# A change to a kernel

A Trainium2 kernel in Tile for eight cores. Each change is traced through the code before it is run; then its result is given, and at the end why.

## The inputs

From the reference program:

~~~python
kernel_name = 'mk_xattn_ffn_d2_seqx_r8_82fae3'
~~~

The reference program's inputs, by name, type and shape, before any split over the cores:

~~~text
x: bfloat16 [64, 128, 128]
ctx_1024: bfloat16 [64, 120, 128]
L0_xattn_W: bfloat16 [128, 128]
L0_xattn_b: bfloat16 [128]
L0_ffn_gate_w: bfloat16 [128, 8]
L0_ffn_sh_gate: bfloat16 [128, 256]
L0_ffn_sh_up: bfloat16 [128, 256]
L0_ffn_sh_down: bfloat16 [256, 128]
L0_ffn_rt_gate: bfloat16 [8, 128, 256]
L0_ffn_rt_up: bfloat16 [8, 128, 256]
L0_ffn_rt_down: bfloat16 [8, 256, 128]
L1_xattn_Wq: bfloat16 [128, 128]
L1_xattn_bq: bfloat16 [128]
L1_xattn_Wk: bfloat16 [128, 128]
L1_xattn_bk: bfloat16 [128]
L1_xattn_Wv: bfloat16 [128, 128]
L1_xattn_bv: bfloat16 [128]
L1_ffn_W_in: bfloat16 [2040, 128]
L1_ffn_b_in: bfloat16 [2040]
L1_ffn_W_out: bfloat16 [128, 2040]
~~~

## The kernel

This version passes the check below.

~~~python
import numpy as np
from concourse import mybir
from concourse.libnrt import PhysicalAddress, get_dma_mask_from_physical, logical_to_physical_core_id
N_GROUPS = 2
GT = 4
M = 120
BIG = 2.0**30
def input_shard_spec():
    s = (("core_a", "core_b", "hbm"), None, None)
    return {"x": s, "ctx_1024": s}
def _tree_tables():
    inner = np.zeros((128, 128), np.float32)
    leaf = np.zeros((128, 128), np.float32)
    for n in range(255):
        col = inner[:, n] if n < 127 else leaf[:, n - 127]
        k, rights = n, 0
        while k:
            up, right = (k - 1) // 2, (k - 1) % 2
            col[up] = BIG if right else -BIG
            rights += right
            k = up
        col[127] = -BIG * rights
    return inner, leaf
def kernel(tc, ins, outs):
    nc = tc.nc
    f32, bf16, fp16 = mybir.dt.float32, mybir.dt.bfloat16, mybir.dt.float16
    Act, Alu, AX = mybir.ActivationFunctionType, mybir.AluOpType, mybir.AxisListType
    out = outs[0]
    V, S, T, G = nc.vector, nc.scalar, nc.tensor, nc.gpsimd
    tree_i, tree_l = _tree_tables()
    sel = np.zeros((8, 8, 128), np.float32)
    for e in range(8):
        sel[e, e, :] = 1.0
    np_bf, np_h = mybir.dt.np(bf16), mybir.dt.np(fp16)
    eye = np.eye(128, dtype=np.float32)
    ident_dram = nc.inline_tensor(eye.astype(np_bf), name="ident")
    identh_dram = nc.inline_tensor(eye.astype(np_h), name="identh")
    tri_dram = nc.inline_tensor(np.concatenate([tree_i, tree_l], axis=1).astype(np_bf), name="tri")
    sel_dram = nc.inline_tensor(sel.reshape(8, 1024).astype(np_bf), name="sel")
    rank8 = np.tile(8.0 - np.arange(8, dtype=np.float32), (128, 4, 1))
    rank_dram = nc.inline_tensor(rank8.reshape(128, 32), name="rank8")
    import contextlib
    with contextlib.ExitStack() as stack:
        wp = stack.enter_context(tc.sbuf_pool(name="weights", bufs=1))
        sp = stack.enter_context(tc.sbuf_pool(name="work", bufs=2))
        pp = stack.enter_context(tc.psum_pool(name="psum", bufs=6))
        pa = stack.enter_context(tc.psum_pool(name="psum_acc", bufs=2))
        xin = [wp.tile([128, GT, 128], bf16, name=f"xin{g}") for g in range(2)]
        ctx = [wp.tile([M, GT, 132], bf16, name=f"ctx{g}") for g in range(2)]
        ident = wp.tile([128, 128], bf16, name="ident")
        idh = wp.tile([128, 128], fp16, name="idh")
        w0 = wp.tile([128, 128], bf16, name="w0")
        vecs = wp.tile([128, 3], bf16, name="vecs")
        wqkv = wp.tile([128, 3, 128], bf16, name="wqkv")
        bv = wp.tile([128, 128], bf16, name="bv")
        gw = wp.tile([128, 8], bf16, name="gw")
        sel_t = wp.tile([8, 1024], bf16, name="sel_t")
        tri = wp.tile([128, 256], bf16, name="tri")
        rank = wp.tile([128, 4, 8], f32, name="rank")
        shg = wp.tile([128, 256], bf16, name="shg")
        shu = wp.tile([128, 256], bf16, name="shu")
        shd = wp.tile([128, 2, 128], bf16, name="shd")
        rtg = wp.tile([128, 8, 256], bf16, name="rtg")
        rtu = wp.tile([128, 8, 256], bf16, name="rtu")
        rtd = wp.tile([128, 16, 128], bf16, name="rtd")
        win_i = wp.tile([128, 8, 128], bf16, name="win_i")
        win_l = wp.tile([128, 8, 128], bf16, name="win_l")
        wout = wp.tile([128, 2040], bf16, name="wout")
        bin8 = wp.tile([128, 256], bf16, name="bin8")
        G.memset(bin8[:], 0.0)
        def load(q, dst, src):
            q.dma_start(out=dst, in_=src)
        def load_x(q, g):
            src = ins["x"][4 * g : 4 * g + 4].rearrange("(q c) (k s) h -> (c k) q (s h)", c=2, s=2)
            load(q, xin[g][:].rearrange("p (q s) h -> p q (s h)", s=2), src)
        def load_ctx(q, g):
            load(q, ctx[g][:, :, 0:128], ins["ctx_1024"][4 * g : 4 * g + 4].rearrange("b m h -> m b h"))
        Q = nc.sync
        load_x(Q, 0)
        load_ctx(S, 0)
        load(Q, ident[:], ident_dram[:, :])
        load(S, w0[:], ins["L0_xattn_W"][:, :])
        load(Q, idh[:], identh_dram[:, :])
        load(Q, vecs[:, 0:1], ins["L0_xattn_b"].rearrange("(h o) -> h o", o=1))
        load_x(Q, 1)
        load_ctx(Q, 1)
        load(Q, gw[:], ins["L0_ffn_gate_w"][:, :])
        load(Q, rank[:], rank_dram[:, :].rearrange("p (a b) -> p a b", a=4))
        load(Q, sel_t[:], sel_dram[:, :])
        load(Q, shg[:], ins["L0_ffn_sh_gate"][:, :])
        load(Q, shu[:], ins["L0_ffn_sh_up"][:, :])
        load(Q, rtg[:], ins["L0_ffn_rt_gate"].rearrange("e h i -> h e i"))
        load(Q, rtu[:], ins["L0_ffn_rt_up"].rearrange("e h i -> h e i"))
        load(Q, shd[:], ins["L0_ffn_sh_down"].rearrange("(c i) h -> i c h", c=2))
        load(Q, rtd[:], ins["L0_ffn_rt_down"].rearrange("e (c i) h -> i (e c) h", c=2))
        for i, k in enumerate(("L1_xattn_bq", "L1_xattn_bk")):
            load(Q, vecs[:, i + 1 : i + 2], ins[k].rearrange("(h o) -> h o", o=1))
        for i, k in enumerate(("L1_xattn_Wq", "L1_xattn_Wk", "L1_xattn_Wv")):
            load(Q, wqkv[:, i, :], ins[k][:, :])
        load(Q, bv[:], ins["L1_xattn_bv"].rearrange("(o h) -> o h", o=1).broadcast_to([128, 128]))
        wv = ins["L1_ffn_W_in"].rearrange("(p n) d -> n p d", p=8)
        load(Q, win_i[0:127], wv[0:127])
        load(Q, win_l[:], wv[127:255])
        load(Q, wout[:], ins["L1_ffn_W_out"][:, :])
        load(Q, bin8[0:8, 0:255], ins["L1_ffn_b_in"].rearrange("(p n) -> p n", p=8))
        load(Q, tri[:], tri_dram[:, :])
        tri_i = tri[:, 0:128]
        tri_l = tri[:, 128:256]
        mhalf = wp.tile([128, GT], f32, name="mhalf")
        G.memset(mhalf[:], -0.5)
        for g in range(2):
            G.memset(ctx[g][:, :, 128:129], 1.0)
        def psum(dt=f32, n=512):
            return pp.tile([128, n], dt, name="ps")
        ctxT = [wp.tile([128, 4 * M], bf16, name=f"ctxT{g}") for g in range(2)]
        cwT = [wp.tile([128, 4 * M], fp16, name=f"cwT{g}") for g in range(2)]
        b0rep = wp.tile([128, 128], bf16, name="b0rep")
        bqrep = wp.tile([128, 128], fp16, name="bqrep")
        bk32 = wp.tile([128, 1], f32, name="bk32")
        wqT = wp.tile([128, 128], bf16, name="wqT")
        kpT = [wp.tile([128, 4 * M], fp16, name=f"kpT{g}") for g in range(2)]
        mT = [wp.tile([128, 4 * M], fp16, name=f"mT{g}") for g in range(2)]
        vp = [wp.tile([M, 4, 132], fp16, name=f"vp{g}") for g in range(2)]
        for g in range(2):
            G.memset(vp[g][:, :, 128:129], 1.0)
        def prep_l0(g):
            t = psum(bf16, 1024)
            for b in range(4):
                T.transpose(t[:, b * M : (b + 1) * M], ctx[g][:, b, 0:128], ident[0:M, 0:M])
            S.copy(out=ctxT[g][:], in_=t[:, 0 : 4 * M])
            if g == 0:
                V.tensor_copy(out=b0rep[:], in_=vecs[:, 0:1].broadcast_to([128, 128]))
            t = psum()
            T.matmul(t[:, 0 : 4 * M], w0[:], ctxT[g][:], start=True, stop=True)
            S.copy(out=cwT[g][:], in_=t[:, 0 : 4 * M])
        scale = float(1.0 / np.sqrt(np.float32(128.0)))
        def prep_l1(g):
            if g == 0:
                V.tensor_copy(out=bqrep[:], in_=vecs[:, 1:2].broadcast_to([128, 128]))
                V.tensor_copy(out=bk32[:], in_=vecs[:, 2:3])
                t = psum(bf16, 1024)
                T.transpose(t[:, 0:128], wqkv[:, 0, :], ident[:])
                S.copy(out=wqT[:], in_=t[:, 0:128])
            t = psum()
            T.matmul(t[:, 0 : 4 * M], wqkv[:, 1, :], ctxT[g][:], start=True, stop=True)
            V.tensor_scalar(out=kpT[g][:], in0=t[:, 0 : 4 * M], scalar1=bk32[:], scalar2=scale, op0=Alu.add, op1=Alu.mult)
            t = psum()
            T.matmul(t[:, 0 : 4 * M], wqT[:], kpT[g][:], start=True, stop=True)
            S.copy(out=mT[g][:], in_=t[:, 0 : 4 * M])
            t = psum()
            for j in range(4):
                T.matmul(t[0:M, j * 128 : j * 128 + 128], ctxT[g][:, j * M : (j + 1) * M], wqkv[:, 2, :], start=True, stop=True)
            V.tensor_tensor(
                out=vp[g][:, :, 0:128],
                in0=t[0:M, :].rearrange("p (a b) -> p a b", a=4),
                in1=bv[0:M, :].unsqueeze(1).broadcast_to([M, 4, 128]),
                op=Alu.add,
            )
        wiT = wp.tile([128, 8, 128], bf16, name="wiT")
        wlT = wp.tile([128, 8, 128], bf16, name="wlT")
        woTi = wp.tile([128, 8, 128], bf16, name="woTi")
        woTl = wp.tile([128, 8, 128], bf16, name="woTl")
        V.memset(wiT[:, :, 127:128], 0.0)
        G.memset(woTi[:], 0.0)
        thr = wp.tile([128, 8], f32, name="thr")
        bin_i = wp.tile([128, 8], f32, name="bin_i")
        bin_l = wp.tile([128, 8], f32, name="bin_l")
        def prep_tree():
            t = psum(bf16, 1024)
            for p in range(8):
                T.transpose(t[:, p * 128 : p * 128 + 127], win_i[0:127, p, :], ident[0:127, 0:127])
            V.tensor_copy(out=wiT[:, :, 0:127], in_=t[:].rearrange("p (a b) -> p a b", a=8)[:, :, 0:127])
            t = psum(bf16, 1024)
            for p in range(8):
                T.transpose(t[:, p * 128 : p * 128 + 128], win_l[:, p, :], ident[:])
            S.copy(out=wlT[:].rearrange("p a b -> p (a b)"), in_=t[:])
            t = psum(bf16, 1024)
            for p in range(8):
                T.transpose(t[0:127, p * 128 : p * 128 + 128], wout[:, p * 255 : p * 255 + 127], ident[:])
            V.tensor_copy(out=woTi[0:127].rearrange("p a b -> p (a b)"), in_=t[0:127])
            t = psum(bf16, 1024)
            for p in range(8):
                T.transpose(t[:, p * 128 : p * 128 + 128], wout[:, p * 255 + 127 : p * 255 + 255], ident[:])
            S.copy(out=woTl[:].rearrange("p a b -> p (a b)"), in_=t[:])
            t = psum(bf16, 1024)
            T.transpose(t[0:127, 0:128], bin8[:, 0:127], ident[:])
            T.transpose(t[:, 128:256], bin8[:, 127:255], ident[:])
            V.memset(thr[:], -1.0)
            V.memset(bin_i[:], 0.0)
            V.tensor_scalar(out=thr[0:127], in0=t[0:127, 0:8], scalar1=-1.0, scalar2=None, op0=Alu.mult)
            V.tensor_copy(out=bin_i[0:127], in_=t[0:127, 0:8])
            V.tensor_copy(out=bin_l[:], in_=t[:, 128:136])
        def layernorm(src):
            st = sp.tile([128, GT, 6], f32, name="st")
            mv = sp.tile([128, GT, 2], f32, name="mv")
            for j in range(GT):
                V.bn_stats(out=st[:, j, :], in_=src[j])
            for j in range(GT):
                V.bn_aggr(out=mv[:, j, :], in_=st[:, j, :])
            rs = sp.tile([128, GT], f32, name="rs")
            ve = sp.tile([128, GT], f32, name="ve")
            V.tensor_scalar_add(out=ve[:], in0=mv[:, :, 1], scalar1=1e-5)
            G.tensor_tensor(out=rs[:], in0=ve[:], in1=mhalf[:], op=Alu.pow)
            xn = sp.tile([128, GT, 128], fp16, name="xn")
            for j in range(GT):
                V.tensor_scalar(
                    out=xn[:, j, :], in0=src[j], scalar1=mv[:, j, 0:1], scalar2=rs[:, j : j + 1],
                    op0=Alu.subtract, op1=Alu.mult,
                )
            return xn
        def transposed(xn, name, by_batch=False):
            t = psum(fp16, 512)
            tv = t[:].rearrange("p (q c s k) -> p q c s k", q=2, c=2, s=2)
            for j in range(GT):
                o = tv[:, j // 2, :, j % 2, :] if by_batch else t[:, j * 128 : j * 128 + 128]
                T.transpose(o, xn[:, j, :], idh[:])
            xT = sp.tile([128, 512], fp16, name=name)
            S.copy(out=xT[:], in_=t[:])
            return xT
        def attention(g, src, keyT, biasT, repl, vals, name):
            xn = layernorm(src)
            xT = transposed(xn, "xT", by_batch=True)
            sc = psum()
            for j in range(GT):
                o = sc[:, j * 128 : j * 128 + M]
                T.matmul(o, xT[:, j * 128 : j * 128 + 128], keyT[g][:, j * M : (j + 1) * M], start=True, stop=False)
                T.matmul(o, repl[:], biasT[g][:, j * M : (j + 1) * M], start=False, stop=True)
            sc3 = sc[:].rearrange("p (a b) -> p a b", a=GT)
            mx = sp.tile([128, GT], f32, name="mx")
            V.tensor_reduce(out=mx[:], in_=sc3[:, :, 0:M], axis=AX.X, op=Alu.max, negate=True)
            pr = sp.tile([128, GT, 128], fp16, name="pr")
            for j in range(GT):
                S.activation(out=pr[:, j, 0:M], in_=sc3[:, j, 0:M], func=Act.Exp, bias=mx[:, j : j + 1])
            t = psum(fp16, 512)
            for j in range(GT):
                T.transpose(t[0:M, j * 128 : j * 128 + 128], pr[:, j, 0:M], idh[:])
            pT = sp.tile([M, 512], fp16, name="pT")
            S.copy(out=pT[:], in_=t[0:M, :])
            res = sp.tile([128, GT, 128], f32, name=name)
            ri = sp.tile([128, GT], f32, name="ri")
            for h in range(2):
                o = psum()
                for k in range(2):
                    for c in range(2):
                        j = 2 * h + c
                        T.matmul(
                            o[64 * c : 64 * c + 64, k * 256 : k * 256 + 129],
                            pT[:, j * 128 + k * 64 : j * 128 + k * 64 + 64], vals[g][:, j, 0:129], start=True, stop=True,
                        )
                o3 = o[:].rearrange("p (a b) -> p a b", a=2)
                V.reciprocal(out=ri[:, 2 * h : 2 * h + 2], in_=o3[:, :, 128])
                for k in range(2):
                    j = 2 * h + k
                    V.scalar_tensor_tensor(
                        out=res[:, j, :], in0=o3[:, k, 0:128], scalar=ri[:, j : j + 1], in1=src[j],
                        op0=Alu.mult, op1=Alu.add,
                    )
            return res
        def glu(gp, up, name):
            th = sp.tile([128, 512], fp16, name="th")
            S.activation(out=th[:], in_=gp[:], func=Act.Tanh, scale=0.5)
            a = sp.tile([128, 512], f32, name="ga")
            V.scalar_tensor_tensor(out=a[:], in0=th[:], scalar=1.0, in1=gp[:], op0=Alu.add, op1=Alu.mult)
            r = sp.tile([128, 512], bf16, name=name)
            V.scalar_tensor_tensor(out=r[:], in0=a[:], scalar=0.5, in1=up[:], op0=Alu.mult, op1=Alu.mult)
            return r
        def moe(g, x):
            xn = layernorm([x[:, j, :] for j in range(GT)])
            xT = transposed(xn, "xT")
            lg = psum()
            for j in range(GT):
                T.matmul(lg[:, 8 * j : 8 * j + 8], xT[:, j * 128 : j * 128 + 128], gw[:], start=True, stop=True)
            l3 = lg[:, 0:32].rearrange("p (a b) -> p a b", a=GT)
            top = sp.tile([128, GT], f32, name="top")
            V.tensor_reduce(out=top[:], in_=l3, axis=AX.X, op=Alu.max)
            eq = sp.tile([128, GT, 8], f32, name="eq")
            V.tensor_tensor(out=eq[:], in0=l3, in1=top[:].unsqueeze(2).broadcast_to([128, GT, 8]), op=Alu.is_ge)
            V.tensor_tensor(out=eq[:], in0=eq[:], in1=rank[:], op=Alu.mult)
            first = sp.tile([128, GT], f32, name="first")
            V.tensor_reduce(out=first[:], in_=eq[:], axis=AX.X, op=Alu.max)
            hot = sp.tile([128, GT, 8], bf16, name="hot")
            V.tensor_tensor(out=hot[:], in0=eq[:], in1=first[:].unsqueeze(2).broadcast_to([128, GT, 8]), op=Alu.is_equal)
            sg = sp.tile([128, GT], f32, name="sg")
            S.activation(out=sg[:], in_=top[:], func=Act.Tanh, scale=0.5)
            V.tensor_scalar(out=sg[:], in0=sg[:], scalar1=0.5, scalar2=0.5, op0=Alu.mult, op1=Alu.add)
            xs = sp.tile([128, GT, 128], fp16, name="xs")
            for j in range(GT):
                V.tensor_scalar(out=xs[:, j, :], in0=xn[:, j, :], scalar1=sg[:, j : j + 1], scalar2=None, op0=Alu.mult)
            xsT = transposed(xs, "xsT")
            t = psum(bf16, 1024)
            for j in range(GT):
                T.transpose(t[0:8, j * 128 : j * 128 + 128], hot[:, j, :], ident[:])
            hotT = sp.tile([8, 512], bf16, name="hotT")
            S.copy(out=hotT[:], in_=t[0:8, 0:512])
            mk = sp.tile([128, 8, 512], bf16, name="mk")
            xe = sp.tile([128, 8, 512], fp16, name="xe")
            for e in range(8):
                t = psum()
                T.matmul(t[:], sel_t[:, e * 128 : e * 128 + 128], hotT[:], start=True, stop=True)
                S.copy(out=mk[:, e, :], in_=t[:])
                (G if e % 4 == 3 else V).tensor_tensor(out=xe[:, e, :], in0=xsT[:], in1=mk[:, e, :], op=Alu.mult)
            acc = pa.tile([128, 512], f32, name="acc")
            def down(a, w, first, last):
                for j in range(GT):
                    T.matmul(
                        acc[:, j * 128 : j * 128 + 128], a[:, j * 128 : j * 128 + 128], w,
                        start=first and j == 0, stop=last, skip_group_check=True,
                    )
            for c in range(2):
                gp, up = psum(), psum()
                cs = slice(128 * c, 128 * c + 128)
                T.matmul(gp[:], shg[:, cs], xT[:], start=True, stop=True)
                T.matmul(up[:], shu[:, cs], xT[:], start=True, stop=True)
                a = glu(gp, up, "act")
                down(a, shd[:, c, :], c == 0, False)
            for c in range(2):
                gp, up = psum(), psum()
                cs = slice(128 * c, 128 * c + 128)
                for e in range(8):
                    T.matmul(gp[:], rtg[:, e, cs], xe[:, e, :], start=e == 0, stop=e == 7)
                for e in range(8):
                    T.matmul(up[:], rtu[:, e, cs], xe[:, e, :], start=e == 0, stop=e == 7)
                a = glu(gp, up, "act")
                for e in range(8):
                    ae = sp.tile([128, 512], bf16, name="ae")
                    (G if e % 4 == 3 else V).tensor_tensor(out=ae[:], in0=a[:], in1=mk[:, e, :], op=Alu.mult)
                    down(ae, rtd[:, 2 * e + c, :], False, c == 1 and e == 7)
            res = sp.tile([128, GT, 128], f32, name="x2")
            V.tensor_tensor(out=res[:].rearrange("p a b -> p (a b)"), in0=acc[:], in1=x[:].rearrange("p a b -> p (a b)"), op=Alu.add)
            return res
        def tree(g, x, dst):
            xn = layernorm([x[:, j, :] for j in range(GT)])
            xT = transposed(xn, "xT")
            acc = pa.tile([128, 512], f32, name="acc")
            for p in range(8):
                li, ll = psum(), psum()
                T.matmul(li[:], wiT[:, p, :], xT[:], start=True, stop=False, skip_group_check=True)
                T.matmul(ll[:], wlT[:, p, :], xT[:], start=True, stop=False)
                dec = sp.tile([128, 512], bf16, name="dec")
                V.tensor_scalar(out=dec[:], in0=li[:], scalar1=thr[:, p : p + 1], scalar2=None, op0=Alu.is_gt)
                T.matmul(li[:], tri_i, dec[:], start=False, stop=True, skip_group_check=True)
                T.matmul(ll[:], tri_l, dec[:], start=False, stop=True)
                ai = sp.tile([128, 512], bf16, name="ai")
                al = sp.tile([128, 512], bf16, name="al")
                S.activation(out=ai[:], in_=li[:], func=Act.Silu, bias=bin_i[:, p : p + 1])
                S.activation(out=al[:], in_=ll[:], func=Act.Silu, bias=bin_l[:, p : p + 1])
                for q, (a, w) in enumerate(((ai, woTi), (al, woTl))):
                    for j in range(GT):
                        T.matmul(
                            acc[:, j * 128 : j * 128 + 128], a[:, j * 128 : j * 128 + 128], w[:, p, :],
                            start=p == 0 and q == 0 and j == 0, stop=p == 7 and q == 1, skip_group_check=True,
                        )
            V.tensor_tensor(out=dst.rearrange("p a b -> p (a b)"), in0=acc[:], in1=x[:].rearrange("p a b -> p (a b)"), op=Alu.add)
        mine = [wp.tile([128, 4, 128], bf16, name=f"mine{g}") for g in range(2)]
        every = [wp.tile([128, 8, 512], bf16, name=f"every{g}") for g in range(2)]
        ov = out.rearrange("(r g q c) (k s) h -> g r (c k) q (s h)", r=8, g=2, q=2, s=2)
        def to_rank0(cc, g):
            ET = mybir.EngineType
            for arm in tc.SwitchCoreId([ET.Pool, ET.SP], n=256):
                rank = arm.logical % 8
                base = arm.logical - rank
                phys = [logical_to_physical_core_id(base + r, arm.node_id_4, trn_type="TRN2") for r in range(8)]
                masks = [get_dma_mask_from_physical(phys[r], phys[0]) for r in range(8)]
                if rank == 0:
                    nc.sync.dma_start(out=ov[g, 0], in_=mine[g][:].rearrange("p (q s) h -> p q (s h)", q=2))
                    cc.wait_entry_barrier(synchronizes=[every[g][:]])
                    cc.wait_inc(cc.sems[g], sum(m.bit_count() for m in masks[1:]), acquire=[every[g][:]])
                    for r in range(1, 8):
                        nc.sync.dma_start(out=ov[g, r], in_=every[g][:, r, :].rearrange("p (q n) -> p q n", q=2))
                else:
                    pa = PhysicalAddress.from_phys(phys[0], node_id=arm.node_id_4)
                    cc.remote_dma(
                        every[g][:, rank, :], mine[g][:].rearrange("p b h -> p (b h)"), remote_sem=cc.sems[g],
                        pid=pa.pnc, routing_id=pa.rid, dma_engine_mask=masks[rank],
                    )
        def att0(g):
            return attention(g, [xin[g][:, j, :] for j in range(GT)], cwT, ctxT, b0rep, ctx, "x1")
        def att1(g, x):
            return attention(g, [x[:, j, :] for j in range(GT)], mT, kpT, bqrep, vp, "x3")
        x1, x2, x3 = [None] * 2, [None] * 2, [None] * 2
        prep_l0(0)
        x1[0] = att0(0)
        prep_l0(1)
        x1[1] = att0(1)
        x2[0] = moe(0, x1[0])
        prep_l1(0)
        x3[0] = att1(0, x2[0])
        prep_l1(1)
        x2[1] = moe(1, x1[1])
        prep_tree()
        x3[1] = att1(1, x2[1])
        with tc.collective(replica_groups=[list(range(8))], shared_outs=[e[:] for e in every], sems=2) as cc:
            for g in range(2):
                tree(g, x3[g], mine[g][:])
                to_rank0(cc, g)
~~~

## The check

Each version is built for the chip and then run in the instruction-level simulator with its race detector on. The run must end, and the outputs must be finite and agree with the reference within bounds. A version can fail by a data race, a semaphore race, a deadlock, NaN or inf, wrong values, a read of memory that it has not written, or a refusal by the build. The simulator fills memory that was never written with NaN and refuses most reads of bytes that still belong to an earlier tile. Tile gives a tile its slot at its first write; tiles of one tag take their slots in the order in which the code first writes them, while other ready work may be reordered; a deadlock over slots is found when the kernel is built.

## Change 1, to the kernel above

~~~diff
--- before.py
+++ after.py
@@ -190,18 +190,21 @@
             V.tensor_scalar(out=thr[0:127], in0=t[0:127, 0:8], scalar1=-1.0, scalar2=None, op0=Alu.mult)
             V.tensor_copy(out=bin_i[0:127], in_=t[0:127, 0:8])
             V.tensor_copy(out=bin_l[:], in_=t[:, 128:136])
+        group = [0]
+        def tile(shape, dt, name):
+            return sp.tile(shape, dt, name=f"{name}_{group[0]}")
         def layernorm(src):
-            st = sp.tile([128, GT, 6], f32, name="st")
-            mv = sp.tile([128, GT, 2], f32, name="mv")
+            st = tile([128, GT, 6], f32, "st")
+            mv = tile([128, GT, 2], f32, "mv")
             for j in range(GT):
                 V.bn_stats(out=st[:, j, :], in_=src[j])
             for j in range(GT):
                 V.bn_aggr(out=mv[:, j, :], in_=st[:, j, :])
-            rs = sp.tile([128, GT], f32, name="rs")
-            ve = sp.tile([128, GT], f32, name="ve")
+            rs = tile([128, GT], f32, "rs")
+            ve = tile([128, GT], f32, "ve")
             V.tensor_scalar_add(out=ve[:], in0=mv[:, :, 1], scalar1=1e-5)
             G.tensor_tensor(out=rs[:], in0=ve[:], in1=mhalf[:], op=Alu.pow)
-            xn = sp.tile([128, GT, 128], fp16, name="xn")
+            xn = tile([128, GT, 128], fp16, "xn")
             for j in range(GT):
                 V.tensor_scalar(
                     out=xn[:, j, :], in0=src[j], scalar1=mv[:, j, 0:1], scalar2=rs[:, j : j + 1],
@@ -214,10 +217,11 @@
             for j in range(GT):
                 o = tv[:, j // 2, :, j % 2, :] if by_batch else t[:, j * 128 : j * 128 + 128]
                 T.transpose(o, xn[:, j, :], idh[:])
-            xT = sp.tile([128, 512], fp16, name=name)
+            xT = tile([128, 512], fp16, name)
             S.copy(out=xT[:], in_=t[:])
             return xT
         def attention(g, src, keyT, biasT, repl, vals, name):
+            group[0] = g
             xn = layernorm(src)
             xT = transposed(xn, "xT", by_batch=True)
             sc = psum()
@@ -226,18 +230,18 @@
                 T.matmul(o, xT[:, j * 128 : j * 128 + 128], keyT[g][:, j * M : (j + 1) * M], start=True, stop=False)
                 T.matmul(o, repl[:], biasT[g][:, j * M : (j + 1) * M], start=False, stop=True)
             sc3 = sc[:].rearrange("p (a b) -> p a b", a=GT)
-            mx = sp.tile([128, GT], f32, name="mx")
+            mx = tile([128, GT], f32, "mx")
             V.tensor_reduce(out=mx[:], in_=sc3[:, :, 0:M], axis=AX.X, op=Alu.max, negate=True)
-            pr = sp.tile([128, GT, 128], fp16, name="pr")
+            pr = tile([128, GT, 128], fp16, "pr")
             for j in range(GT):
                 S.activation(out=pr[:, j, 0:M], in_=sc3[:, j, 0:M], func=Act.Exp, bias=mx[:, j : j + 1])
             t = psum(fp16, 512)
             for j in range(GT):
                 T.transpose(t[0:M, j * 128 : j * 128 + 128], pr[:, j, 0:M], idh[:])
-            pT = sp.tile([M, 512], fp16, name="pT")
+            pT = tile([M, 512], fp16, "pT")
             S.copy(out=pT[:], in_=t[0:M, :])
-            res = sp.tile([128, GT, 128], f32, name=name)
-            ri = sp.tile([128, GT], f32, name="ri")
+            res = tile([128, GT, 128], f32, name)
+            ri = tile([128, GT], f32, "ri")
             for h in range(2):
                 o = psum()
                 for k in range(2):
@@ -257,43 +261,44 @@
                     )
             return res
         def glu(gp, up, name):
-            th = sp.tile([128, 512], fp16, name="th")
+            th = tile([128, 512], fp16, "th")
             S.activation(out=th[:], in_=gp[:], func=Act.Tanh, scale=0.5)
-            a = sp.tile([128, 512], f32, name="ga")
+            a = tile([128, 512], f32, "ga")
             V.scalar_tensor_tensor(out=a[:], in0=th[:], scalar=1.0, in1=gp[:], op0=Alu.add, op1=Alu.mult)
-            r = sp.tile([128, 512], bf16, name=name)
+            r = tile([128, 512], bf16, name)
             V.scalar_tensor_tensor(out=r[:], in0=a[:], scalar=0.5, in1=up[:], op0=Alu.mult, op1=Alu.mult)
             return r
         def moe(g, x):
+            group[0] = g
             xn = layernorm([x[:, j, :] for j in range(GT)])
             xT = transposed(xn, "xT")
             lg = psum()
             for j in range(GT):
                 T.matmul(lg[:, 8 * j : 8 * j + 8], xT[:, j * 128 : j * 128 + 128], gw[:], start=True, stop=True)
             l3 = lg[:, 0:32].rearrange("p (a b) -> p a b", a=GT)
-            top = sp.tile([128, GT], f32, name="top")
+            top = tile([128, GT], f32, "top")
             V.tensor_reduce(out=top[:], in_=l3, axis=AX.X, op=Alu.max)
-            eq = sp.tile([128, GT, 8], f32, name="eq")
+            eq = tile([128, GT, 8], f32, "eq")
             V.tensor_tensor(out=eq[:], in0=l3, in1=top[:].unsqueeze(2).broadcast_to([128, GT, 8]), op=Alu.is_ge)
             V.tensor_tensor(out=eq[:], in0=eq[:], in1=rank[:], op=Alu.mult)
-            first = sp.tile([128, GT], f32, name="first")
+            first = tile([128, GT], f32, "first")
             V.tensor_reduce(out=first[:], in_=eq[:], axis=AX.X, op=Alu.max)
-            hot = sp.tile([128, GT, 8], bf16, name="hot")
+            hot = tile([128, GT, 8], bf16, "hot")
             V.tensor_tensor(out=hot[:], in0=eq[:], in1=first[:].unsqueeze(2).broadcast_to([128, GT, 8]), op=Alu.is_equal)
-            sg = sp.tile([128, GT], f32, name="sg")
+            sg = tile([128, GT], f32, "sg")
             S.activation(out=sg[:], in_=top[:], func=Act.Tanh, scale=0.5)
             V.tensor_scalar(out=sg[:], in0=sg[:], scalar1=0.5, scalar2=0.5, op0=Alu.mult, op1=Alu.add)
-            xs = sp.tile([128, GT, 128], fp16, name="xs")
+            xs = tile([128, GT, 128], fp16, "xs")
             for j in range(GT):
                 V.tensor_scalar(out=xs[:, j, :], in0=xn[:, j, :], scalar1=sg[:, j : j + 1], scalar2=None, op0=Alu.mult)
             xsT = transposed(xs, "xsT")
             t = psum(bf16, 1024)
             for j in range(GT):
                 T.transpose(t[0:8, j * 128 : j * 128 + 128], hot[:, j, :], ident[:])
-            hotT = sp.tile([8, 512], bf16, name="hotT")
+            hotT = tile([8, 512], bf16, "hotT")
             S.copy(out=hotT[:], in_=t[0:8, 0:512])
-            mk = sp.tile([128, 8, 512], bf16, name="mk")
-            xe = sp.tile([128, 8, 512], fp16, name="xe")
+            mk = tile([128, 8, 512], bf16, "mk")
+            xe = tile([128, 8, 512], fp16, "xe")
             for e in range(8):
                 t = psum()
                 T.matmul(t[:], sel_t[:, e * 128 : e * 128 + 128], hotT[:], start=True, stop=True)
@@ -322,13 +327,14 @@
                     T.matmul(up[:], rtu[:, e, cs], xe[:, e, :], start=e == 0, stop=e == 7)
                 a = glu(gp, up, "act")
                 for e in range(8):
-                    ae = sp.tile([128, 512], bf16, name="ae")
+                    ae = tile([128, 512], bf16, "ae")
                     (G if e % 4 == 3 else V).tensor_tensor(out=ae[:], in0=a[:], in1=mk[:, e, :], op=Alu.mult)
                     down(ae, rtd[:, 2 * e + c, :], False, c == 1 and e == 7)
-            res = sp.tile([128, GT, 128], f32, name="x2")
+            res = tile([128, GT, 128], f32, "x2")
             V.tensor_tensor(out=res[:].rearrange("p a b -> p (a b)"), in0=acc[:], in1=x[:].rearrange("p a b -> p (a b)"), op=Alu.add)
             return res
         def tree(g, x, dst):
+            group[0] = g
             xn = layernorm([x[:, j, :] for j in range(GT)])
             xT = transposed(xn, "xT")
             acc = pa.tile([128, 512], f32, name="acc")
@@ -336,12 +342,12 @@
                 li, ll = psum(), psum()
                 T.matmul(li[:], wiT[:, p, :], xT[:], start=True, stop=False, skip_group_check=True)
                 T.matmul(ll[:], wlT[:, p, :], xT[:], start=True, stop=False)
-                dec = sp.tile([128, 512], bf16, name="dec")
+                dec = tile([128, 512], bf16, "dec")
                 V.tensor_scalar(out=dec[:], in0=li[:], scalar1=thr[:, p : p + 1], scalar2=None, op0=Alu.is_gt)
                 T.matmul(li[:], tri_i, dec[:], start=False, stop=True, skip_group_check=True)
                 T.matmul(ll[:], tri_l, dec[:], start=False, stop=True)
-                ai = sp.tile([128, 512], bf16, name="ai")
-                al = sp.tile([128, 512], bf16, name="al")
+                ai = tile([128, 512], bf16, "ai")
+                al = tile([128, 512], bf16, "al")
                 S.activation(out=ai[:], in_=li[:], func=Act.Silu, bias=bin_i[:, p : p + 1])
                 S.activation(out=al[:], in_=ll[:], func=Act.Silu, bias=bin_l[:, p : p + 1])
                 for q, (a, w) in enumerate(((ai, woTi), (al, woTl))):
~~~

### Trace

1. The diff, hunk by hunk.
- `group = [0]` and `tile(shape, dt, name)` are new. The helper allocates from `sp` under the name `f"{name}_{group[0]}"`.
- `layernorm`: `st`, `mv`, `rs`, `ve` and `xn` go through the helper.
- `transposed`: the result, called `xT` or `xsT`.
- `attention`: sets `group[0] = g`; `mx`, `pr`, `pT`, `x1`/`x3` and `ri`.
- `glu`: `th`, `ga` and `act`.
- `moe`: sets `group[0] = g`; `top`, `eq`, `first`, `hot`, `sg`, `xs`, `hotT`, `mk`, `xe`, `ae` and `x2`.
- `tree`: sets `group[0] = g`; `dec`, `ai` and `al`.
- No shape, dtype, engine, PSUM tile, semaphore or instruction changes. Only the tags of `sp` change.

2. Is the cell set before each use? `layernorm`, `transposed` and `glu` are called only from `attention`, `moe` and `tree`, and each of those assigns `group[0] = g` on its first line. `att0(0)` gives `st_0`, `att0(1)` gives `st_1`, `moe(0, x1[0])` returns to `_0`, and `att1(1, x2[1])` gives `_1`. The name is formed in Python at the call, so later assignments do not reach back. Closed.

3. Does a tile now share a tag with one of another shape? `x1_0`, `x2_0` and `x3_0` stay distinct, and `xT_0` and `xsT_0` are both [128, 512] fp16. Every tag keeps the single shape it had. The name `tile` hides nothing used elsewhere, since the other allocations are methods (`wp.tile`, `pa.tile`). Closed.

4. Can the new rotation form a slot cycle? Take `act`. Before, four `glu` calls per `moe` shared 2 slots with the other group's; now each group has 2 of its own. `act_0` for c=0 is read by `down` and released, and the third `act_0` waits for that. `ae_0` has 16 tiles over 2 slots: tile 2 waits for `down` of tile 0, whose matmuls need only `acc`, `rtd` and tile 0. The waits of each tag are a subset of the earlier ones, because cross-group waits vanish. PSUM is still 6 `ps` plus 2 `acc` slots in the same code order. With more freedom the scheduler may start group 1 work earlier, but `ps` first writes still come in code order. Nothing in the diff adds a wait.

5. Data lifetime: `x1[1]` is made by `att0(1)` and read by `moe(1, x1[1])` after `att1(0, x2[0])`. Its tag is now `x1_1`, with one tile ever, so nothing can reuse it. `mk_0` and `xe_0` also have one tile each. No read meets a later tile's bytes.

6. Space: what does doubling the tags cost? In bytes per partition, padded to 32, the `work` tags for one group are:
- Small: st 96, eq 128, hot 64, and mv, rs, ve, mx, ri, top, first, sg at 32 each = 256. Sum 544.
- 1024 each: xn, xT, xsT, pr, pT, th, act, xs, hotT, ae, dec, ai, al. That is 13, or 13312.
- 2048 each: x1, x2, x3, ga = 8192.
- `mk` and `xe`: 8·512·2 = 8192 each, 16384.
One set is 38432. With `bufs=2` it is 76864. Before the change that was the whole pool; now both groups use every name, so it is 153728.

7. The `weights` pool, bufs=1:
- xin 2048, ctx 2112: 4160.
- ident, idh, w0 768; vecs 32; wqkv 768; bv 256; gw 32: 6016.
- sel_t 2048, tri 512, rank 128: 8704.
- shg, shu, shd 1536; rtg, rtu, rtd 12288: 22528.
- win_i, win_l 4096; wout 4080 padded to 4096; bin8 512; mhalf 32: 31264.
- ctxT 1920, cwT 1920, b0rep and bqrep 512, bk32 32, wqT 256: 35904.
- kpT 1920, mT 1920, vp 2112: 41856.
- wiT, wlT, woTi, woTl 8192; thr, bin_i, bin_l 96: 50144.
- mine 2048; every 2·8192 = 16384: 68576.

8. Totals: before, 68576 + 76864 = 145440 bytes, which fits comfortably. After, 68576 + 153728 = 222304 bytes. The Trainium skill's SBUF page gives trn2 224 KiB active per partition, of which about 208 KiB is usable after 16 KiB of DMA-descriptor scratch, that is 212992 bytes. The excess is 9312 bytes.

9. Could padding or rounding explain the excess? Padding adds only a few hundred bytes: about 16 for each of the small tags over four slots, plus a few in `weights`. Without it the sum is still above 221000. The excess stands.

10. Could the unused second slot be left unreserved? `mk_0`, `xe_0`, `x1_0`, `x2_0`, `x3_0`, `xsT_0`, `xs_0` and `hotT_0` each hold one tile, so their second slots are never written. Dropping them would save 25600 per group, 51200 in all, and the sum would be 171104, which fits. However, `sp` is opened with `bufs=2`, and a tag shares `bufs` slots sized to its largest tile; no printed line shrinks that for a tag with one tile. Likewise, were the 16 KiB scratch not taken, 222304 would lie under 229376. The page counts the scratch out.

11. Operand legality and writers: every tile is still written by the same instruction before its first read, with the same dtype, and GpSimd's operands remain in SBUF. The collective's `every`, `mine` and `cc.sems` are untouched. Nothing further is found.

12. Weighing: dependencies only loosen, and names resolve rightly, so no race, deadlock or wrong value follows. The one fault is space: two groups times two slots of 38432 bytes, with 68576 of weights, is 222304 against about 208 KiB. It would be met while the pools are placed, before any run. The remaining doubt is whether slots that are never used are reserved. The forecast is a refusal by the build for lack of SBUF.

Verdict before the run: the build refuses it (chance of passing: 20 in 100).

### Result

The version was refused by the build.

~~~text
ValueError: Not enough space for pool "work" with 150.125 kb per partition, max_allocated=0 in MemoryType.SB. There was 140.875 kb per partition left
Pool allocated at kernel.py:56
~~~

## Trying a fix

Steps 6 and 8 found it: 150.125 kb is step 6's 153728 bytes for "work"; 140.875 kb is the 144256 left, so 9472 are missing. Step 10's unwritten second slots of `mk` and `xe` waste 32768. One slot per group supplies the space and keeps the groups separate.

~~~diff
--- before.py
+++ after.py
@@ -298,6 +298,6 @@
             hotT = tile([8, 512], bf16, "hotT")
             S.copy(out=hotT[:], in_=t[0:8, 0:512])
-            mk = tile([128, 8, 512], bf16, "mk")
-            xe = tile([128, 8, 512], fp16, "xe")
+            mk = wp.tile([128, 8, 512], bf16, name=f"mk_{g}")
+            xe = wp.tile([128, 8, 512], fp16, name=f"xe_{g}")
             for e in range(8):
                 t = psum()
~~~

`work` falls by 65536 bytes to 88192, `weights` grows by 32768, and 111488 remain for `work`, so 23296 are spare. `moe` runs once per group, so each single-slot tag holds one tile and adds no wait. The other group tags stay. The remaining risk is a slot cycle or ordering fault that the space refusal hid; the waits are only fewer and `ps` keeps its code order, so that risk is small. Chance of passing: 92 in 100.

The patched version passed the check.

The run confirms that the space suffices and that no hidden fault follows; the patched version was not run on a chip. The patch cures the fault and gives up no overlap, since `mk` and `xe` keep a tile per group. The forecast's "the waits are only fewer" is false: `xT` of `att1(0, x2[0])` gains a wait on that of `att0(0)`. The idle second slots of `x1`, `x2` and `x3` were another place.

## Why change 1 failed

The rule is that a tag owns as many slots as its pool's `bufs`, where no line shrinks that for the tag, whether or not they are ever written. It follows from `bufs=2` where `sp` is opened and from the match of step 6's sum with the message. In the first kernel the two groups shared each tag, so one pair of slots served both and the pool stayed at 76864 bytes.

On a chip. The build refuses this version, so no program exists and nothing reaches a chip.

The trace in hindsight. The forecast was right, by the real cause. Steps 6 to 8 decided it.

Step 8 is false in "The excess is 9312 bytes": by the message it is 9472; the 160 bytes between are not explained by the printed allocations.

Step 4 is false in "The waits of each tag are a subset of the earlier ones", and with it in "Nothing in the diff adds a wait". Taking each third tile to wait for the first, `xT` of `att1(0, x2[0])` formerly followed that of `att0(1)` and now follows that of `att0(0)`. It is harmless, as the data already order these. Step 12 repeats the error in "dependencies only loosen".

The result settles the doubt of step 10: unwritten second slots are reserved. The patched version removes them for `mk` and `xe` only, so by the printed allocations it occupies 189536 bytes, not the 171104 computed there.

To carry over. When a change splits shared pool tags into per-group tags, multiply one set of tags by the number of groups and by `bufs`, add the resident weights, and compare with usable SBUF; if the sum does not fit, large tags that are allocated only once can do with one slot.
